# A change to a kernel

A Trainium2 kernel in raw Bass. Each change is traced through the code before it is run; then its result is given, and at the end why.

## The inputs

From the reference program:

~~~python
kernel_name = 'mk_cond_seq_d2_seqx_r4_11c476'
~~~

The reference program's inputs, by name, type and shape:

~~~text
x: float32 [64, 64, 256]
cond_1024: float32 [64, 256]
mask_BxSxSx11_ik0: int32 [64, 64, 64, 11]
L0_cond_W_self: float32 [256, 512]
L0_cond_b_self: float32 [256]
L0_cond_w_bias: float32 [11]
L0_cond_b_bias: float32 []
L0_cond_Wq: float32 [2, 256, 256]
L0_cond_bq: float32 [2, 256]
L0_cond_Wk: float32 [2, 256, 256]
L0_cond_bk: float32 [2, 256]
L0_cond_Wout: float32 [2, 16, 16, 256]
L0_cond_bout: float32 [2, 256]
L1_cond_Wqkv: float32 [256, 768]
L1_cond_bqkv: float32 [768]
L1_cond_Wproj: float32 [256, 256]
L1_cond_bproj: float32 [256]
L1_cond_W1: float32 [256, 1024]
L1_cond_b1: float32 [1024]
L1_cond_W2: float32 [1024, 256]
L1_cond_b2: float32 [256]
L1_cond_Wt: float32 [256, 1536]
L1_cond_bt: float32 [1536]
L1_cond_g1: float32 [256]
L1_cond_be1: float32 [256]
L1_cond_g2: float32 [256]
L1_cond_be2: float32 [256]
~~~

## The kernel

This version passes the check below. Parts that the changes do not touch are left out, as marked.

~~~python
from contextlib import ExitStack
import numpy as np
import concourse.bass as bass
import concourse.mybir as mybir
F32 = mybir.dt.float32
F32R = mybir.dt.float32r
I32 = mybir.dt.int32
ALU = mybir.AluOpType
ACT = mybir.ActivationFunctionType
AX = mybir.AxisListType
NB = 64
N = 64
T = NB * N
M = 20
L = 11
GB = 4
GT = GB * N
NG = NB // GB
NT = 2 * NG
NEG = -9000000000000000.0
EPS = 1e-05
VEC = {}
# ... lines 23 to 27 left out
NV = _at
ROWS = ("bself", "bo0", "bo1", "btg1", "bproj", "btg2", "b2")
HP = 32
VE = 4 * 17
TERMS = ((0, 0), (0, 1), (1, 0))
def build(nc, xT, x, adj, condT, wSx_in, wSq_in, wL0, wT, wA, wM1, wM2, vecs, rows, ident_in, out):
    def dram(name, shape):
        t = nc.dram_tensor(name, shape, F32)
        return t.ap() if hasattr(t, "ap") else t
# ... lines 37 to 39 left out
    with ctx:
        def sem(name):
            return ctx.enter_context(nc.semaphore(name))
        def sems(name, n):
            return [sem(f"{name}{i}") for i in range(n)]
        PS = ctx.enter_context(nc.psum_tensor("PS", [128, 8, 512], F32))
        def sb(name, shape, dt=F32, on=ctx):
            return on.enter_context(nc.sbuf_tensor(name, shape, dt))
# ... lines 48 to 52 left out
        X = sb("X", [128, NT, 256])
# ... lines 54 to 115 left out
        wqs = wQ[:, 0:1024].rearrange("p (j n) -> p j n", j=2)
        wAs = wQ[:, 0:2048].rearrange("p (j n) -> p j n", j=2)
        Vd1 = [wQ[:, 1088 * i:1088 * i + 1088].rearrange("p (b k e) -> p b k e", b=GB, k=8) for i in range(2)]
        wm1 = wms[:, 0:2048].rearrange("p (j n) -> p j n", j=2)
# ... lines 120 to 128 left out
        TP = Xw[:, 1536:2048].rearrange("p (c b) -> p c b", c=8)
# ... lines 130 to 134 left out
        d_ad = sem("d_ad")
        d_q, d_m1, d_m2 = (sems(n, 4) for n in ("d_q", "d_m1", "d_m2"))
        d_qb = sem("d_qb")
        d_x, d_xt, d_kd0, d_kd1, d_gt, d_gtm = (
            sems(n, k) for n, k in (("d_x", 3), ("d_xt", 2), ("d_kd0", 2), ("d_kd1", 2),
                                    ("d_gt", 2), ("d_gtm", 2)))
        s_qbm, s_qd, s_mod, s_gatem, s_self, s_tsf, s_K, s_V, s_Q, s_S, s_T, s_O = (
            sem(n) for n in ("s_qbm", "s_qd", "s_mod", "s_gatem", "s_self", "s_tsf", "s_K", "s_V", "s_Q", "s_S", "s_T", "s_O"))
        s_th, s_K1, s_Q1, s_V1, s_S1, s_T1, s_O1, s_R1, s_pj, s_m1, s_m2 = (
            sem(n) for n in ("s_th", "s_K1", "s_Q1", "s_V1", "s_S1", "s_T1", "s_O1", "s_R1", "s_pj", "s_m1", "s_m2"))
        s_warm, s_setup, s_wql, s_bo, s_si, s_silu, s_tp, s_ab, s_gs, s_qs = (
            sem(n) for n in ("s_warm", "s_setup", "s_wql", "s_bo", "s_si", "s_silu", "s_tp", "s_ab", "s_gs", "s_qs"))
        s_nz, s_sf, s_l2, s_l3, s_l4, s_bias, s_sb, s_mx, s_kr, s_rec, s_o, s_x1 = (
            sem(n) for n in ("s_nz", "s_sf", "s_l2", "s_l3", "s_l4", "s_bias", "s_sb", "s_mx", "s_kr", "s_rec", "s_o",
                             "s_x1"))
        s_bs, s_ba, s_be, s_xn, s_k1, s_m1x, s_d1, s_rc1, s_o1, s_y, s_gh, s_gl, s_y2 = (
            sem(n) for n in ("s_bs", "s_ba", "s_be", "s_xn", "s_k1", "s_m1x", "s_d1", "s_rc1", "s_o1", "s_y", "s_gh",
                             "s_gl", "s_y2"))
        s_ce, s_q4, s_wqh, s_adf, s_sfT, s_v0, s_q0, s_p, s_pt, s_wah, s_w1h, s_w2h = (
            sem(n) for n in ("s_ce", "s_q4", "s_wqh", "s_adf", "s_sfT", "s_v0", "s_q0", "s_p", "s_pt", "s_wah", "s_w1h", "s_w2h"))
        s_v1d = sem("s_v1d")
        d_t2 = sem("d_t2")
        s_hf, s_q1, s_v1, s_e1, s_pt1, s_ot, s_g = (
            sem(n) for n in ("s_hf", "s_q1", "s_v1", "s_e1", "s_pt1", "s_ot", "s_g"))
        s_half, s_sfh, s_sfl, s_zk, s_zv, s_vo, s_zk1, s_zv1, s_vo1, s_l1, s_sub, s_oa, s_us, s_u, s_wal, s_w1l, s_w2l = (
            sem(n) for n in ("s_half", "s_sfh", "s_sfl", "s_zk", "s_zv", "s_vo", "s_zk1", "s_zv1", "s_vo1", "s_l1", "s_sub", "s_oa", "s_us",
# ... lines 161 to 163 left out
        def v(name, c=0, w=1):
            a = VEC[name][0] + c
            return vec[:, a:a + w]
        def spread(ap, n):
            return ap.unsqueeze(len(ap.shape)).to_broadcast([*ap.shape, n])
        xTv = xT.rearrange("(c p) t -> p c t", p=128)
        xv = x.rearrange("(t p) f -> p t f", p=128)
        outv = out.rearrange("(t p) f -> p t f", p=128)
        adjv = adj.rearrange("(i p) c -> p i c", p=128)
        block = ctx.enter_context(nc.Block())
        def values_bank(g):
            return 2 if g == NG - 1 else 3
        def outputs_bank(g, i, r):
            return 2 * r if g == NG - 1 and i else 4 + 2 * i + r
        def turned_outputs_bank(g):
            return 2 if g == NG - 2 else 1
        def projection_bank(g):
            return 3 if g in (NG - 4, NG - 3) else 0
        def bank(g, q):
            return (q if q < 2 else 2 + q) if g == 0 else 4 + (q + 2) % 4
        @block.sync
        def _(e):
            def load_x(g):
                e.dma_start(xs[g % 3][:, :, :], xTv[:, :, g * GT:(g + 1) * GT]).then_inc(d_x[g % 3], 16)
            def load_adj(g):
                e.dma_start(ad[:, :, :], adjv[:, 2 * g:2 * g + 2, :]).then_inc(d_ad, 16)
            def load_query(g):
                q4 = qb_mem[g * GB:(g + 1) * GB, :].rearrange("(i b) f -> b i f", b=2)
                for b in range(2):
                    e.dma_start(qbt[64 * b:64 * b + 64, :, :], q4[b].unsqueeze(0).to_broadcast([64, 2, 256])
                                ).then_inc(d_qb, 16)
            def load_gate(g):
                q4 = gate_mem[g * GB:(g + 1) * GB, 0:512].rearrange("(i b) f -> b i f", b=2)
                for b in range(2):
                    e.dma_start(gt[g % 2][64 * b:64 * b + 64, :, :], q4[b].unsqueeze(0).to_broadcast([64, 2, 512])
                                ).then_inc(d_gt[g % 2], 16)
            def load_gate_mlp(g):
                q4 = gate_mem[g * GB:(g + 1) * GB, 512:1024].rearrange("(i b) f -> b i f", b=2)
                for b in range(2):
                    e.dma_start(gtm[g % 2][64 * b:64 * b + 64, :, :], q4[b].unsqueeze(0).to_broadcast([64, 2, 512])
                                ).then_inc(d_gtm[g % 2], 16)
            def store(g):
                for t in (2 * g, 2 * g + 1):
                    e.wait_ge(s_x3, t + 1)
                    e.dma_start(outv[:, t, :], X[:, t, :]).then_inc(d_out, 16)
            def gat(s):
# ... lines 210 to 213 left out
                    e.wait_ge(s_sf, 2 * s + 2)
                    load_query(s + 1)
                if 2 <= s <= NG + 1:
                    g = s - 2
                    if g == 2:
                        e.wait_ge(s_bo, 2)
                    if g == 3:
                        e.wait_ge(s_ab, 8)
                    e.dma_start(X[:, 2 * g:2 * g + 2, :], xv[:, 2 * g:2 * g + 2, :]).then_inc(d_xt[g % 2], 16)
                if 2 <= s < NG:
                    e.wait_ge(s_adf, s)
                    load_adj(s)
                if 1 <= s <= NG:
                    g = s - 1
                    e.wait_ge(s_kr, g // 2 + 1)
                    if g >= 2:
                        e.wait_ge(s_S, 2 * (g - 1))
                    if g < 2:
                        e.wait_ge(s_zk, 2)
                    for k in range(8):
                        e.dma_start(Kd0[g % 2][16 * k:16 * k + 16, :, :, 20 * (k % 4):20 * (k % 4) + 20].rearrange(
                            "p c b m -> p (c b) m"), Kr[16 * k:16 * k + 16, g % 2, :, :].rearrange(
                                "p c (b m) -> p (c b) m", m=M)).then_inc(d_kd0[g % 2], 16)
                if s == 1:
                    e.wait_ge(s_adf, 1)
                    load_adj(1)
                if 3 <= s < 7:
                    k = s - 3
                    if k == 0:
                        e.wait_ge(s_wql, 1)
                    e.dma_start(wAs[:, :, k * 256:(k + 1) * 256], wA[:, :, k * 256:(k + 1) * 256]).then_inc(d_q[k], 16)
                if s == 3:
                    e.wait_ge(s_gs, 2)
                    e.dma_start(gate_mem, gS).then_inc(d_gm, 16)
                if s == 5:
                    e.wait_ge(d_gm, 16)
            def scatter(g):
                if g == 0:
                    e.wait_ge(s_zk1, 2)
                if g >= 2:
                    e.wait_ge(s_S1, 2 * (g - 1))
                for k in range(8):
                    e.dma_start(Kd1[g % 2][16 * k:16 * k + 16, :, :, 64 * (k % 2):64 * (k % 2) + 64].rearrange(
                        "p c b k -> p (c b) k"), k1[g % 2][16 * k:16 * k + 16, :, :].rearrange(
                            "p c (b k) -> p (c b) k", k=N)).then_inc(d_kd1[g % 2], 16)
            def att(s):
                if 5 <= s <= NG + 2:
                    e.wait_ge(s_x2, s - 4)
                    load_gate(s - 3)
                if s < NG:
                    e.wait_ge(s_k1, s + 1)
                if 3 <= s < 7:
                    k = s - 3
                    e.dma_start(wm1[:, :, k * 256:(k + 1) * 256], wM1[:, :, k * 256:(k + 1) * 256]).then_inc(d_m1[k], 16)
                if 8 <= s < 12:
                    k = s - 8
                    e.dma_start(wm2[:, 2 * k:2 * k + 2, :], wM2[:, 2 * k:2 * k + 2, :]).then_inc(d_m2[k], 16)
                if s == 12 or s == 14:
                    load_gate_mlp(s // 2 - 6)
                if s < NG:
                    scatter(s)
                if s == 2:
                    e.wait_ge(s_x1, NT)
                    load_gate(0)
                    load_gate(1)
            def mlp(s):
                if s <= NG:
                    e.wait_ge(s_x3, 2 * (s - 2))
                    load_gate_mlp(s - 1)
                store(s - 2)
# ... lines 284 to 321 left out
        def _(e):
            def turn(out, x):
                return e.transpose(out, x, ident[:, :])
            def product(out, weights, acts, n):
                for j in range(n):
                    for p, q in TERMS:
                        last = e.matmul(out, weights(p, j), acts(q, j), start=j == 0 and p + q == 0,
                                        stop=j == n - 1 and p == 1)
                return last
# ... lines 331 to 343 left out
            def query_parts(g):
                for i in range(2):
                    for j in range(2):
                        for b in range(2):
                            k = GB * g + 2 * i + b
                            a = e.matmul(PS[64 * b:64 * b + 64, 4 + 2 * g + i, 0:256], spread(cT[:, j, k], N), wSq[:, j, :],
                                         start=j == 0, stop=j == 1)
                    a.then_inc(s_qd, 1)
            def all_query_parts():
                for j in range(2):
                    a = e.matmul(PS[0:64, 3, 0:256], cT[:, j, :], wSq[:, j, :], start=j == 0, stop=j == 1)
                a.then_inc(s_qbm, 1)
            def turn_features(g):
                e.wait_ge(s_sf, 2 * g + 2)
                if g == 0:
                    e.wait_ge(d_id, 16)
                else:
                    e.wait_ge(s_sfT, g)
                    e.wait_ge(s_kr, g // 2)
                for i in range(2):
                    for c in range(2):
                        a = turn(PS[:, 2, c * GT + i * 128:c * GT + (i + 1) * 128],
                                 sft[g % 4][:, i, c * 128:(c + 1) * 128])
                a.then_inc(s_tsf, 1)
            def keys(g):
                if g == 1:
                    e.wait_ge(d_gk, 16)
                e.wait_ge(s_sf, 2 * g + 2)
                e.wait_ge(s_sfT, g + 1)
                for dc in range(4):
                    for j in range(2):
                        a = e.matmul(PS[:, 1 + dc // 2, dc % 2 * 160:(dc % 2 + 1) * 160],
                                     wG[:, j, dc * 128:(dc + 1) * 128],
                                     sfT[:, j, :, :].rearrange("p g (b n) -> p (g b) n", n=N)[:, :, 0:M],
                                     start=j == 0, stop=j == 1)
                a.then_inc(s_K, 1)
# ... lines 380 to 393 left out
            def queries(g, d):
                if g == 0:
                    e.wait_ge(s_wql, 1)
                e.wait_ge(s_sfl, g + 1)
                if d and g % 2 == 0:
# ... lines 399 to 428 left out
            def weights_turned(g, i):
                e.wait_ge(s_p, 2 * g + i + 1)
                if i:
                    e.wait_ge(s_pt, 4 * g + 2)
                elif g:
                    e.wait_ge(s_o, 2 * g)
                p = t0[i][:, :, :, :].rearrange("p k h m -> p (k h m)")
                for r in range(2):
                    for c in range(4):
                        k = 4 * r + c
                        a = turn(PS[:, 6 + r, c * 128:(c + 1) * 128], p[:, k * 128:(k + 1) * 128])
                    a.then_inc(s_T, 1)
            def outputs(g, i):
# ... lines 442 to 445 left out
                if i == 0:
                    e.wait_ge(s_sb, 2 * g + 2)
                elif g == NG - 1:
                    e.wait_ge(s_k1, 2)
                    e.wait_ge(s_v1, 1)
                for r in range(2):
                    for c in range(4):
# ... lines 453 to 473 left out
            def gat(s):
# ... lines 475 to 494 left out
                if 1 <= s <= NG:
                    queries(s - 1, 0)
                if s % 2 == 0 and s < NG:
                    turn_features(s)
                if s == NG:
# ... lines 500 to 503 left out
                    queries(s - 1, 1)
                if s == NG:
                    turn_norm(1)
                if 0 <= a < NG:
                    outputs(a, 0)
                    weights_turned(a, 1)
                if s == 1:
                    modulation()
            def turn_norm(n):
                e.wait_ge(s_xn, 2 * n + 2)
                if n:
                    e.wait_ge(s_hf, n)
                    if n == NG + 2:
                        e.wait_ge(s_y, NG - 2)
                else:
                    e.wait_ge(s_v0, NG - 1)
                for i in range(2):
                    for c in range(2):
                        a = turn(PS[:, 3, c * GT + i * 128:c * GT + (i + 1) * 128], xn[n % 2][:, i, c * 128:(c + 1) * 128])
                a.then_inc(s_th, 1)
            def scores1(g, i):
                if i == 0:
                    e.wait_ge(s_q1, g + 1)
                    e.wait_ge(d_kd1[g % 2], 128 * (g // 2 + 1))
                    if g:
                        e.wait_ge(s_pt1, 2 * g)
                    else:
                        e.wait_ge(s_o, NT - 1)
                        e.wait_ge(s_pt, 4 * NG)
                else:
                    e.wait_ge(s_d1, 2 * g + 1)
                for c in range(2):
                    for b in range(2):
                        for r in range(4):
                            a = e.matmul(PS[64 * b:64 * b + 64, 4 + r, c * 128:(c + 1) * 128],
                                         q1[g % 2][32 * r:32 * r + 32, c, (2 * i + b) * N:(2 * i + b + 1) * N],
                                         Kd1[g % 2][32 * r:32 * r + 32, c, 2 * i + b, :], start=True, stop=True)
                a.then_inc(s_S1, 1)
            def keys1(g):
                e.wait_ge(s_hl, g + 1)
                if g == 0:
                    e.wait_ge(s_wal, 4)
                    e.wait_ge(s_q0, 2 * NG - 1)
                elif g >= 5:
                    e.wait_ge(s_y, g - 4)
                else:
                    e.wait_ge(s_k1, g)
                    if g == 2:
                        e.wait_ge(s_o, NT)
                for c in range(2):
                    a = product(PS[:, 0, c * GT:(c + 1) * GT],
                                lambda p, j: wAr[:, p, j, 256 + c * 128:256 + (c + 1) * 128],
                                lambda p, j: h[g % 2][:, p, j, :], 2)
                a.then_inc(s_K1, 1)
            def queries1(g):
                e.wait_ge(s_hl, g + 1)
                if g >= 3:
                    e.wait_ge(s_ot, g - 2)
                elif g:
                    e.wait_ge(s_q1, g)
                else:
                    e.wait_ge(s_q0, 2 * NG)
                for c in range(2):
                    a = product(PS[:, 1, c * GT:(c + 1) * GT], lambda p, j: wAr[:, p, j, c * 128:(c + 1) * 128],
                                lambda p, j: h[g % 2][:, p, j, :], 2)
                a.then_inc(s_Q1, 1)
            def values1(g):
                if g == 0:
                    e.wait_ge(s_v0, NG)
                elif g >= 2:
                    e.wait_ge(s_o1, 2 * (g - 1))
                else:
                    e.wait_ge(s_v1, 1)
                    e.wait_ge(s_o, NT)
                for i in range(2):
                    a = product(PS[:, 2, i * 256:(i + 1) * 256], lambda p, j: h[g % 2][:, p, j, i * 128:(i + 1) * 128],
                                lambda q, j: wAr[:, q, j, 768:1024], 2)
                a.then_inc(s_V1, 1)
            def weights_turned1(g, i):
                t = 2 * g + i
                e.wait_ge(s_e1, t + 1)
                if i == 0:
                    e.wait_ge(s_d1, t + 2)
                p = E1[i][:, :, :].rearrange("p h k -> p (h k)")
                for k in range(8):
                    a = turn(PS[:, 4 + 2 * i + k // 4, k % 4 * 128:(k % 4 + 1) * 128], p[:, k * 128:(k + 1) * 128])
                a.then_inc(s_T1, 1)
            def outputs1(g, i):
                t = 2 * g + i
                e.wait_ge(s_pt1, t + 1)
                if i == 0 and g < NG - 1:
                    e.wait_ge(s_v1, g + 2)
                    e.wait_ge(s_v1d, g + 1)
                else:
                    e.wait_ge(s_o1, t)
                if t == NT - 2:
                    e.wait_ge(s_ot, NG - 1)
                for p in range(8):
                    for q in range(4):
                        a = e.matmul(PS[32 * q:32 * q + 32, 2, 34 * p:34 * p + 34], PT1[i][:, p, 32 * q:32 * q + 32],
                                     Vd1[g % 2][:, 2 * i + q // 2, p, :], start=True, stop=True)
                a.then_inc(s_O1, 1)
            def turn_outputs(g):
                e.wait_ge(s_o1, 2 * g + 2)
                if g < NG - 2:
                    e.wait_ge(s_q1, g + 3)
                elif g == NG - 1:
                    e.wait_ge(s_g, 4)
                for i in range(2):
                    for c in range(2):
                        a = turn(PS[:, turned_outputs_bank(g), c * GT + i * 128:c * GT + (i + 1) * 128], o1[i][:, c * 128:(c + 1) * 128])
                a.then_inc(s_R1, 1)
            def projection(g):
                e.wait_ge(s_ol, g + 1)
                if g < NG - 4:
                    e.wait_ge(s_k1, g + 5)
                elif g == NG - 4:
                    e.wait_ge(s_hf, NG + 2)
                elif g == NG - 3:
                    e.wait_ge(s_y, g)
                elif g == NG - 2:
                    e.wait_ge(s_g, 2)
                else:
                    e.wait_ge(s_y2, 1)
                for i in range(2):
                    for j in range(2):
                        for p, q in TERMS:
                            a = e.matmul(PS[:, projection_bank(g), i * 256:(i + 1) * 256], oT[:, q, j, i * 128:(i + 1) * 128],
                                         wAr[:, p, j, 512:768], start=j == 0 and p + q == 0, stop=j == 1 and p == 1)
                a.then_inc(s_pj, 1)
            def att(s):
                a = s - 2
                scores1(a, 0)
                outputs1(a - 1, 0)
                if s < NG:
                    keys1(s)
                else:
                    hidden(0, 0)
                turn_norm(s + 1)
                scores1(a, 1)
                outputs1(a - 1, 1)
                queries1(s - 1)
                if s > 3:
                    values1(s - 1)
                weights_turned1(a, 0)
                weights_turned1(a, 1)
                if s == 3:
                    values1(s - 1)
                if a >= 2:
                    projection(a - 2)
                turn_outputs(a - 1)
            def hidden(g, q):
                if q == 0:
                    e.wait_ge(s_hl, NG + g + 1)
                    if g == 0:
                        e.wait_ge(s_w1l, 4)
                k = bank(g, q)
                if g:
                    if g == 1 and q < 2:
                        e.wait_ge(s_pt1, NT)
                    else:
                        e.wait_ge(s_g, 8 * (g - 1) + 2 * q + 2)
                elif q == 0:
                    e.wait_ge(s_y, NG - 4)
                elif q == 1:
                    e.wait_ge(s_ot, NG - 2)
                else:
                    e.wait_ge(s_pt1, NT - 1)
                for c in range(2):
                    m = 2 * q + c
                    a = product(PS[:, k, c * GT:(c + 1) * GT], lambda p, j: w1r[:, p, j, m * 128:(m + 1) * 128],
                                lambda p, j: h[g % 2][:, p, j, :], 2)
                a.then_inc(s_m1, 1)
            def second(g, i):
                if g == 0:
                    e.wait_ge(s_w2l, 4)
                e.wait_ge(s_gl, 4 * (g + 1))
                if g < 2 and i == 0:
                    e.wait_ge(s_y, NG - 1 + g)
                elif g < 1:
                    e.wait_ge(s_ot, NG)
                else:
                    e.wait_ge(s_y2, 2 * (g - 1) + i + 1)
                for j in range(8):
                    for p, q in TERMS:
                        a = e.matmul(PS[:, i, 0:256], g2[g % 2][:, q, j, i * 128:(i + 1) * 128], w2r[:, p, j, :],
                                     start=j == 0 and p + q == 0, stop=j == 7 and p == 1)
                a.then_inc(s_m2, 1)
            def mlp(s):
                if s < NG:
                    turn_norm(NG + s)
                for k in range(2):
                    if 1 <= s <= NG:
                        hidden(s - 1, 2 * k)
                        hidden(s - 1, 2 * k + 1)
                    if s >= 2:
                        second(s - 2, k)
# ... lines 701 to 711 left out
            for s in range(1, NG):
                gat(s)
            turn_norm(0)
            gat(NG)
            keys1(0)
# ... lines 717 to 777 left out
        def _(e):
# ... lines 779 to 791 left out
            def soften(g, i):
                t = 2 * g + i
                t3 = t0[i][:, :, :, 0:M]
                e.wait_ge(s_S, t + 1)
                e.wait_ge(s_bias, t + 1)
                e.tensor_tensor(t3, PS[:, 4:6, :].rearrange("p r (d x) -> p (r d) x", d=2)[:, :, 0:160].rearrange(
                    "p k (h m) -> p k h m", m=M), bias[g % 2][i][:, :, :].rearrange("p r (d m) -> p (r d) m", d=2)
                    .unsqueeze(2).to_broadcast([128, 4, 8, M]), ALU.add).then_inc(s_sb, 1)
                e.wait_ge(s_sb, t + 1)
                e.tensor_reduce(mx0[i][:, :], t3.rearrange("p k h m -> p (k h) m"), AX.X, ALU.max).then_inc(s_mx, 1)
            def weigh(g, i):
                t = 2 * g + i
                acc = PS[:, 4 + 2 * i:6 + 2 * i, 0:272].rearrange("p r (h e) -> p r h e", e=17)
                e.wait_ge(s_O, t + 1)
                e.reciprocal(rec0[i][:, :, :], acc[:, :, :, 16]).then_inc(s_rec, 1)
                e.wait_ge(s_rec, t + 1)
                e.tensor_tensor(o0[i][:, :, :, :].rearrange("p r d (h e) -> p r (d h) e", e=16), acc[:, :, :, 0:16],
                                spread(rec0[i][:, :, :], 16), ALU.mult).then_inc(s_o, 1)
# ... lines 810 to 822 left out
            def rectify(g, i):
                t = 2 * g + i
                e.wait_ge(s_u, t + 1)
                e.wait_ge(d_xt[g % 2], 16 * (g // 2 + 1))
                e.scalar_tensor_tensor(out=X[:, t, :], in0=u0[i][:, :], scalar=0.0, in1=X[:, t, :], op0=ALU.max,
                                       op1=ALU.add).then_inc(s_x1, 1)
            def keys(g):
                e.wait_ge(s_K, g // 2 + 1)
                for i in range(2):
                    if g >= 2:
                        e.wait_ge(d_kd0[i], 128 * (g // 2))
                for d in range(2):
                    a = e.tensor_tensor(Kr[:, :, 2 * d:2 * d + 2, :].rearrange("p g c x -> p c g x"),
                                        PS[:, 1 + d, 0:320].rearrange("p (c g x) -> p c g x", c=2, g=2),
                                        spread(spread(v("bk0", 2 * d, 2), 2), 80), ALU.add)
                a.then_inc(s_kr, 1)
# ... lines 839 to 871 left out
            def scales(n):
                e.wait_ge(s_tp, 2)
                A, B, gn, be, sh = ((mA1, mB1, "g1", "be1", 0), (mA2, mB2, "g2", "be2", 4))[n]
                e.tensor_scalar(TP[:, sh + 2:sh + 4, :], TP[:, sh + 2:sh + 4, :], 1.0, None, ALU.add).then_inc(s_ab, 1)
                e.wait_ge(s_ab, 4 * n + 1)
                e.tensor_tensor(A[:, :, :], TP[:, sh + 2:sh + 4, :], spread(v(gn, 0, 2), 64), ALU.mult).then_inc(s_ab, 1)
                e.tensor_tensor(B[:, :, :], TP[:, sh + 2:sh + 4, :], spread(v(be, 0, 2), 64), ALU.mult).then_inc(s_ab, 1)
                e.wait_ge(s_ab, 4 * n + 3)
                e.tensor_tensor(B[:, :, :], B[:, :, :], TP[:, sh:sh + 2, :], ALU.add).then_inc(s_ab, 1)
            def output_biases():
                e.tensor_tensor(boB[:, :], boB[:, :], boT[:, 0:256], ALU.add).then_inc(s_bo, 1)
                e.wait_ge(s_bo, 1)
                e.tensor_tensor(boB[:, :], boB[:, :], boT[:, 256:512], ALU.add).then_inc(s_bo, 1)
            def prepare():
                e.wait_ge(d_vec, 16)
                e.tensor_scalar(bqs[:, 0:4], v("bq0", 0, 4), 0.25, None, ALU.mult).then_inc(s_setup, 1)
                e.tensor_scalar(bqs[:, 4:6], v("bqkv", 0, 2), 0.25, None, ALU.mult).then_inc(s_setup, 1)
                e.wait_ge(s_ce, 1)
                e.tensor_scalar(cE, cE, 1.0, None, ALU.add).then_inc(s_si, 1)
                e.wait_ge(s_si, 1)
                e.reciprocal(cE, cE).then_inc(s_si, 1)
                e.wait_ge(s_si, 2)
                e.wait_ge(d_c, 16)
                e.tensor_tensor(cE, cE, cT, ALU.mult).then_inc(s_silu, 1)
            def gat(s):
# ... lines 897 to 902 left out
                if s == 1:
                    e.wait_ge(s_qbm, 1)
                    e.tensor_copy(qS, PS[0:64, 3, 0:256]).then_inc(s_qs, 1)
                    e.wait_ge(s_wqh, 1)
                    e.tensor_tensor(wqr[:, 1, :, :], wqs, wqr[:, 0, :, :], ALU.subtract).then_inc(s_wql, 1)
                    prepare()
                if 0 <= a < NG:
# ... lines 910 to 912 left out
                if s == 3 or s == 5:
                    scales((s - 3) // 2)
                if s == 7 or s == 9:
                    statistics((s - 7) // 2)
                if s == 11:
# ... lines 918 to 921 left out
                if s == 15:
# ... lines 923 to 927 left out
                    statistics(3)
                if s < NG and s % 2:
                    keys(s)
                if 1 <= a <= NG:
# ... lines 932 to 944 left out
            def statistics(n):
                g = n % NG
                for i in range(2):
                    if n < NG:
                        e.wait_ge(s_x1, 2 * g + i + 1)
                    else:
                        e.wait_ge(s_x2, g + 1)
                    e.bn_stats(st[i][:, :], X[:, 2 * g + i, :]).then_inc(s_bs, 1)
                for i in range(2):
                    e.wait_ge(s_bs, 2 * n + i + 1)
                    e.bn_aggr(mv[n % 2][:, i, :], st[i][:, :]).then_inc(s_ba, 1)
                e.wait_ge(s_ba, 2 * n + 2)
                e.tensor_scalar(mv[n % 2][:, :, 1], mv[n % 2][:, :, 1], EPS, None, ALU.add).then_inc(s_be, 1)
            def normalize(n):
                e.wait_ge(s_pw, n + 1)
                if n >= 2:
                    e.wait_ge(s_th, n - 1)
                for i in range(2):
                    e.tensor_scalar(xn[n % 2][:, i, :], X[:, 2 * (n % NG) + i, :], mv[n % 2][:, i, 0:1], rs[n % 2][:, i:i + 1],
                                    ALU.subtract, ALU.mult).then_inc(s_xn, 1)
            def scores_of():
                return PS[:, 4:8, 0:256].rearrange("p r (h k) -> p r h k", k=N)
            def by_row_tile(x):
                return x[:, :].rearrange("p (r h) -> p r h", r=4)
            def maximum(g, i):
                e.wait_ge(s_S1, 2 * g + i + 1)
                e.tensor_reduce(by_row_tile(mx1[i]), scores_of(), AX.X, ALU.max).then_inc(s_m1x, 1)
            def difference(g, i):
                e.wait_ge(s_m1x, 2 * g + i + 1)
                e.tensor_tensor(E1[i][:, :, :].rearrange("p (r h) k -> p r h k", r=4), scores_of(), spread(by_row_tile(mx1[i]), N),
                                ALU.subtract).then_inc(s_d1, 1)
            def keys1(g):
                e.wait_ge(s_K1, g + 1)
                if g >= 2:
                    e.wait_ge(d_kd1[g % 2], 128 * (g // 2))
                e.tensor_tensor(k1[g % 2][:, :, :], PS[:, 0, :].rearrange("p (c t) -> p c t", c=2),
                                spread(v("bqkv", 2, 2), GT), ALU.add).then_inc(s_k1, 1)
            def odd_values1(g):
                e.wait_ge(s_V1, g + 1)
                for o in range(2):
                    a = e.tensor_copy(
                        Vd1[g % 2][64 * o:64 * o + 64, 1:4:2, :, 17 * o:17 * o + 16],
                        PS[64:128, 2, :].rearrange("p (i x) -> p i x", i=2)[:, :, 128 * o:128 * o + 128]
                        .rearrange("p i (k e) -> p i k e", e=16))
                a.then_inc(s_v1d, 1)
            def weigh1(g, i):
                t = 2 * g + i
                acc = PS[:, 2, 0:272].rearrange("p (h e) -> p h e", e=17)
                e.wait_ge(s_O1, t + 1)
                e.reciprocal(rec1[i][:, :], acc[:, :, 16]).then_inc(s_rc1, 1)
                e.wait_ge(s_rc1, t + 1)
                e.tensor_tensor(o1[i][:, :].rearrange("p (h e) -> p h e", e=16), acc[:, :, 0:16],
                                spread(rec1[i][:, :], 16), ALU.mult).then_inc(s_o1, 1)
            def gate(g):
                e.wait_ge(s_pj, g + 1)
                e.wait_ge(d_gt[g % 2], 32 * (g // 2 + 1))
                if g:
                    e.wait_ge(s_x2, g)
                e.tensor_tensor(y1[:, :, :], PS[:, projection_bank(g), :].rearrange("p (i f) -> p i f", i=2), gt[g % 2][:, :, 0:256],
                                ALU.mult).then_inc(s_y, 1)
            def att(s):
                a = s - 2
                maximum(a, 0)
                difference(a, 0)
                weigh1(a - 1, 0)
                maximum(a, 1)
                if s == 3:
                    difference(a, 1)
                    weigh1(a - 1, 1)
                else:
                    weigh1(a - 1, 1)
                    difference(a, 1)
                if s < NG:
                    keys1(s)
                statistics(s + 2)
                if s == 3:
                    normalize(s + 2)
                    rectify(NG - 1, 0)
                    rectify(NG - 1, 1)
                    odd_values1(s - 1)
                else:
                    odd_values1(s - 1)
                    normalize(s + 2)
                if a >= 2:
                    gate(a - 2)
            def split_hidden(g, q):
                n = 4 * g + q
                if n == 0:
                    e.wait_ge(s_w2l, 4)
                e.wait_ge(s_g, 2 * n + 2)
                if g >= 2:
                    e.wait_ge(s_m2, 2 * (g - 1))
                elif g:
                    e.wait_ge(s_S1, NT)
                at = g2[g % 2]
# ... lines 1040 to 1146 left out
        def _(e):
            def exps(g, i):
                t3 = t0[i][:, :, :, 0:M].rearrange("p k h m -> p (k h) m")
                e.wait_ge(s_sub, 2 * g + i + 1)
                e.activation(t3, t3, ACT.Exp).then_inc(s_p, 1)
# ... lines 1152 to 1163 left out
            def queries(g, d):
                e.wait_ge(s_Q, 2 * g + d + 1)
                if g == 0:
                    e.wait_ge(s_setup, 4)
                for c in range(2):
                    a = e.activation(Q0[g % 2][:, d, c, :], PS[:, d, c * GT:(c + 1) * GT], ACT.Identity,
                                     bias=bqs[:, 2 * d + c:2 * d + c + 1], scale=0.25)
                a.then_inc(s_q0, 1)
            def weights_turned(g, i):
                for r in range(2):
                    e.wait_ge(s_T, 4 * g + 2 * i + r + 1)
                    e.activation(PT0[i][:, r, :], PS[:, 6 + r, :], ACT.Copy).then_inc(s_pt, 1)
            def features(g):
                e.wait_ge(s_tsf, g + 1)
                if g == 0:
                    e.wait_ge(d_vec, 16)
                for c in range(2):
                    a = e.activation(sfT[:, c, g % 2, :], PS[:, 2, c * GT:(c + 1) * GT], ACT.Identity, bias=v("bself", c))
                a.then_inc(s_sfT, 1)
            def labels(g):
                e.wait_ge(d_ad, 16 * (g + 1))
                if g:
                    e.wait_ge(s_l1, 2 * g)
                    e.wait_ge(s_l3, 2 * g)
                e.activation(adf[:, :, :], ad[:, :, :], ACT.Copy).then_inc(s_adf, 1)
            def gat(s):
                a = s - 2
                if 2 <= s < NG:
                    labels(s - 1)
                if s < NG and s % 2:
                    features(s)
                if s == 1:
# ... lines 1196 to 1218 left out
                if s == NG - 1:
                    labels(s)
                if s % 2 == 0 and 4 <= s < 12:
                    k = s // 2 - 2
                    e.wait_ge(d_q[k], 16)
                    e.activation(wAr[:, 0, :, k * 256:(k + 1) * 256], wAs[:, :, k * 256:(k + 1) * 256], ACT.Copy
                                 ).then_inc(s_wah, 1)
            def modulate(n):
                A, B = (mA1, mB1) if n < NG else (mA2, mB2)
                g = n % NG
                e.wait_ge(s_th, n + 1)
                if n == 0:
                    e.wait_ge(s_ab, 8)
                for c in range(2):
                    for b in range(GB):
                        k = g * GB + b
                        a = e.activation(hf[n % 2][:, c, b * N:(b + 1) * N], PS[:, 3, c * GT + b * N:c * GT + (b + 1) * N],
                                         ACT.Identity, bias=B[:, c, k:k + 1], scale=A[:, c, k:k + 1])
                a.then_inc(s_hf, 1)
            def exps1(g, i):
                e.wait_ge(s_d1, 2 * g + i + 1)
                e.activation(E1[i][:, :, :], E1[i][:, :, :], ACT.Exp).then_inc(s_e1, 1)
            def queries1(g):
                e.wait_ge(s_Q1, g + 1)
                for c in range(2):
                    a = e.activation(q1[g % 2][:, c, :], PS[:, 1, c * GT:(c + 1) * GT], ACT.Identity,
                                     bias=bqs[:, 4 + c:5 + c], scale=0.25)
                a.then_inc(s_q1, 1)
            def values1(g):
                e.wait_ge(s_V1, g + 1)
                if g == 0:
                    e.wait_ge(s_vo1, 2)
                for o in range(2):
                    for b in range(1 if g else 2):
                        a = e.activation(
                            Vd1[g % 2][64 * o:64 * o + 64, b:4:2, :, 17 * o:17 * o + 16],
                            PS[64 * b:64 * b + 64, 2, :].rearrange("p (i x) -> p i x", i=2)[:, :, 128 * o:128 * o + 128]
                            .rearrange("p i (k e) -> p i k e", e=16), ACT.Copy)
                a.then_inc(s_v1, 1)
            def weights_turned1(g, i):
                e.wait_ge(s_T1, 2 * g + i + 1)
                e.activation(PT1[i][:, :, :], PS[:, 4 + 2 * i:6 + 2 * i, :].rearrange("p r (k t) -> p (r k) t", t=128), ACT.Copy
                             ).then_inc(s_pt1, 1)
            def outputs1(g):
                e.wait_ge(s_R1, g + 1)
                if g:
                    e.wait_ge(s_ol, g)
                for c in range(2):
                    a = e.activation(oTf[:, c, :], PS[:, turned_outputs_bank(g), c * GT:(c + 1) * GT], ACT.Identity, bias=v("bqkv", 4 + c))
                a.then_inc(s_ot, 1)
            def att(s):
                a = s - 2
                exps1(a, 0)
                modulate(s + 1)
                if s == 3:
                    exps1(a, 1)
                    queries1(s - 1)
                else:
                    queries1(s - 1)
                    exps1(a, 1)
                weights_turned1(a, 0)
                weights_turned1(a, 1)
                values1(s - 1)
                outputs1(a - 1)
                if 4 <= s < 8:
                    k = s - 4
                    e.wait_ge(d_m1[k], 16)
                    e.activation(w1r[:, 0, :, k * 256:(k + 1) * 256], wm1[:, :, k * 256:(k + 1) * 256], ACT.Copy
                                 ).then_inc(s_w1h, 1)
                if 9 <= s < 13:
                    k = s - 9
                    e.wait_ge(d_m2[k], 16)
                    e.activation(w2r[:, 0, 2 * k:2 * k + 2, :], wm2[:, 2 * k:2 * k + 2, :], ACT.Copy).then_inc(s_w2h, 1)
            def gelus(g, q):
                n = 4 * g + q
                e.wait_ge(s_m1, n + 1)
                if n >= 2:
                    e.wait_ge(s_gl, n - 1)
                for c in range(2):
                    e.activation(g32[q % 2][:, c, :], PS[:, bank(g, q), c * GT:(c + 1) * GT], ACT.Gelu,
                                 bias=v("b1", 2 * q + c)).then_inc(s_g, 1)
            def mlp(s):
                if s < NG:
                    modulate(NG + s)
                if 1 <= s <= NG:
                    for q in range(4):
                        gelus(s - 1, q)
# ... lines 1306 to 1314 left out
            for s in range(1, NG):
                gat(s)
            modulate(0)
            gat(NG)
            modulate(1)
            queries1(0)
            modulate(2)
            exps(NG - 1, 0)
            values1(0)
            weights_turned(NG - 1, 0)
            exps(NG - 1, 1)
            weights_turned(NG - 1, 1)
            modulate(3)
            exps1(0, 0)
            queries1(1)
            exps1(0, 1)
            weights_turned1(0, 0)
            weights_turned1(0, 1)
            values1(1)
            for s in range(3, NG + 1):
                att(s)
            exps1(NG - 1, 0)
            exps1(NG - 1, 1)
            weights_turned1(NG - 1, 0)
            weights_turned1(NG - 1, 1)
            outputs1(NG - 2)
            for q in range(4):
                gelus(0, q)
            gelus(1, 0)
            modulate(NG + 2)
            gelus(1, 1)
            gelus(1, 2)
            outputs1(NG - 1)
            gelus(1, 3)
            modulate(NG + 3)
            for q in range(4):
                gelus(2, q)
            modulate(NG + 4)
            for q in range(4):
                gelus(3, q)
# ... lines 1355 to 1357 left out
        def _(e):
            def feature_halves(g):
                e.wait_ge(s_sfT, g + 1)
                if g:
                    e.wait_ge(s_Q, 2 * g)
                e.tensor_copy(sfr[:, 0, :, :], sfT[:, :, g % 2, :]).then_inc(s_sfh, 1)
                e.wait_ge(s_sfh, g + 1)
                e.tensor_tensor(sfr[:, 1, :, :], sfT[:, :, g % 2, :], sfr[:, 0, :, :], ALU.subtract).then_inc(s_sfl, 1)
            def label_products(g):
                for i in range(2):
                    t = 2 * g + i
                    e.wait_ge(s_adf, g + 1)
                    if t == 0:
                        e.wait_ge(d_vec, 16)
                    if t >= 2:
                        e.wait_ge(s_l2, t - 1)
                    e.tensor_tensor(tmp[i][:, :, :], adf[:, i, :].rearrange("p (m l) -> p m l", l=L),
                                    v("wb", 0, L).unsqueeze(1).to_broadcast([128, 40, L]), ALU.mult).then_inc(s_l1, 1)
            def difference(g, i):
                t3 = t0[i][:, :, :, 0:M].rearrange("p k h m -> p (k h) m")
                e.wait_ge(s_mx, 2 * g + i + 1)
                e.tensor_tensor(t3, t3, spread(mx0[i][:, :], M), ALU.subtract).then_inc(s_sub, 1)
# ... lines 1380 to 1393 left out
            def gat(s):
# ... lines 1395 to 1397 left out
                if 1 <= s <= NG:
                    label_products(s - 1)
                if s % 2 and 5 <= s < 13:
                    k = (s - 5) // 2
                    e.wait_ge(s_wah, k + 1)
                    e.tensor_tensor(wAr[:, 1, :, k * 256:(k + 1) * 256], wAs[:, :, k * 256:(k + 1) * 256],
                                    wAr[:, 0, :, k * 256:(k + 1) * 256], ALU.subtract).then_inc(s_wal, 1)
                if s == 13:
# ... lines 1406 to 1422 left out
            def root(n):
                e.wait_ge(s_be, n + 1)
                e.tensor_tensor(rs[n % 2][:, :], mv[n % 2][:, :, 1], half[:, :], ALU.pow).then_inc(s_pw, 1)
            def halves(n):
                e.wait_ge(s_hf, n + 1)
                if 2 <= n <= NG + 1:
                    e.wait_ge(s_V1, n - 1)
                e.tensor_copy(h[n % 2][:, 0, :, :], hf[n % 2][:, :, :]).then_inc(s_hh, 1)
                e.wait_ge(s_hh, n + 1)
                e.tensor_tensor(h[n % 2][:, 1, :, :], hf[n % 2][:, :, :], h[n % 2][:, 0, :, :], ALU.subtract).then_inc(s_hl, 1)
            def output_halves(g):
                e.wait_ge(s_ot, g + 1)
                if g:
                    e.wait_ge(s_pj, g)
                e.tensor_copy(oT[:, 0, :, :], oTf[:, :, :]).then_inc(s_oh, 1)
                e.wait_ge(s_oh, g + 1)
                e.tensor_tensor(oT[:, 1, :, :], oTf[:, :, :], oT[:, 0, :, :], ALU.subtract).then_inc(s_ol, 1)
            def bias(g):
                e.wait_ge(d_gt[g % 2], 32 * (g // 2 + 1))
                e.wait_ge(s_xn, 2 * g + 2)
                e.tensor_tensor(X[:, 2 * g:2 * g + 2, :], X[:, 2 * g:2 * g + 2, :], gt[g % 2][:, :, 256:512], ALU.add
                                ).then_inc(s_xb, 1)
            def residual(g):
                e.wait_ge(s_xb, g + 1)
                e.wait_ge(s_y, g + 1)
                e.tensor_tensor(X[:, 2 * g:2 * g + 2, :], X[:, 2 * g:2 * g + 2, :], y1[:, :, :], ALU.add
                                ).then_inc(s_x2, 1)
            def att(s):
                a = s - 2
                if 2 <= a <= NG + 1:
                    bias(a - 2)
                if s == 3:
                    root(s + 2)
                    halves(s + 1)
                else:
                    halves(s + 1)
                    root(s + 2)
                if 2 <= a <= NG + 1:
                    residual(a - 2)
                if 1 <= a <= NG:
                    output_halves(a - 1)
                if 4 <= s < 8:
                    k = s - 4
                    e.wait_ge(s_w1h, k + 1)
                    e.tensor_tensor(w1r[:, 1, :, k * 256:(k + 1) * 256], wm1[:, :, k * 256:(k + 1) * 256],
                                    w1r[:, 0, :, k * 256:(k + 1) * 256], ALU.subtract).then_inc(s_w1l, 1)
                if 9 <= s < 13:
                    k = s - 9
                    e.wait_ge(s_w2h, k + 1)
                    e.tensor_tensor(w2r[:, 1, 2 * k:2 * k + 2, :], wm2[:, 2 * k:2 * k + 2, :], w2r[:, 0, 2 * k:2 * k + 2, :],
                                    ALU.subtract).then_inc(s_w2l, 1)
            def bias2(g):
                for i in range(2):
                    t = 2 * g + i
                    e.wait_ge(d_gtm[g % 2], 32 * (g // 2 + 1))
                    e.wait_ge(s_xn, NT + 2 * g + 2)
                    e.tensor_tensor(X[:, t, :], X[:, t, :], gtm[g % 2][:, i, 256:512], ALU.add).then_inc(s_xb2, 1)
            def residual2(g):
                for i in range(2):
                    t = 2 * g + i
                    if t < NT - 1:
                        e.wait_ge(s_xb2, t + 1)
                        e.wait_ge(s_y2, t + 1)
                        e.tensor_tensor(X[:, t, :], X[:, t, :], y2[i][:, :], ALU.add).then_inc(s_x3, 1)
            def mlp(s):
                if s < NG:
                    halves(NG + s)
                bias2(s - 2)
                if s < NG - 1:
                    root(NG + s + 1)
                residual2(s - 2)
# ... lines 1494 to 1536 left out
def kernel(**inputs):
# ... lines 1538 to 1540 left out
    def chunks(w):
        return np.ascontiguousarray(w.reshape(-1, 128, w.shape[1]).transpose(1, 0, 2))
    def column(b):
        return b.reshape(-1, 128).T
    def heads(w):
        return w.reshape(-1, 4, 2, 2, 16).transpose(0, 2, 1, 3, 4).reshape(-1, 256)
# ... lines 1547 to 1557 left out
    wA = np.concatenate([heads(Wqkv[:, 0:256]), heads(Wqkv[:, 256:512]), a["L1_cond_Wproj"], wV], axis=1)
# ... lines 1559 to 1577 left out
    args = [nc.dram_tensor(k, w.shape, mybir.dt.from_np(w.dtype), kind="ExternalInput").ap() for k, w in arrays.items()]
    out = nc.dram_tensor("out_0", (T, 256), F32, kind="ExternalOutput").ap()
# ... lines 1580 to 1583 left out
~~~

## The check

Each version is built for the chip and then run in the instruction-level simulator with its race detector on. The run must end, and the outputs must be finite and agree with the reference within bounds. A version can fail by a data race, a semaphore race, a deadlock, NaN or inf, wrong values, a read of memory that it has not written, or a refusal by the build. The simulator fills memory that was never written with NaN and refuses most reads of bytes that still belong to an earlier tile.

## Change 1, to the kernel above

~~~diff
--- before.py
+++ after.py
@@ -179,6 +179,8 @@
             return 2 if g == NG - 2 else 1
         def projection_bank(g):
             return 3 if g in (NG - 4, NG - 3) else 0
+        def values1_bank(g):
+            return 3 if g >= 3 else 2
         def bank(g, q):
             return (q if q < 2 else 2 + q) if g == 0 else 4 + (q + 2) % 4
         @block.sync
@@ -223,6 +225,11 @@
                 if 2 <= s < NG:
                     e.wait_ge(s_adf, s)
                     load_adj(s)
+                if s % 2 and 3 <= s < 10:
+                    k = s // 2 - 1
+                    if k == 0:
+                        e.wait_ge(s_wql, 1)
+                    e.dma_start(wAs[:, :, k * 256:(k + 1) * 256], wA[:, :, k * 256:(k + 1) * 256]).then_inc(d_q[k], 16)
                 if 1 <= s <= NG:
                     g = s - 1
                     e.wait_ge(s_kr, g // 2 + 1)
@@ -237,11 +244,6 @@
                 if s == 1:
                     e.wait_ge(s_adf, 1)
                     load_adj(1)
-                if 3 <= s < 7:
-                    k = s - 3
-                    if k == 0:
-                        e.wait_ge(s_wql, 1)
-                    e.dma_start(wAs[:, :, k * 256:(k + 1) * 256], wA[:, :, k * 256:(k + 1) * 256]).then_inc(d_q[k], 16)
                 if s == 3:
                     e.wait_ge(s_gs, 2)
                     e.dma_start(gate_mem, gS).then_inc(d_gm, 16)
@@ -513,6 +515,9 @@
                 e.wait_ge(s_xn, 2 * n + 2)
                 if n:
                     e.wait_ge(s_hf, n)
+                    if 6 <= n <= NG + 2:
+                        e.wait_ge(s_v1, n - 2)
+                        e.wait_ge(s_v1d, n - 3)
                     if n == NG + 2:
                         e.wait_ge(s_y, NG - 2)
                 else:
@@ -570,13 +575,15 @@
             def values1(g):
                 if g == 0:
                     e.wait_ge(s_v0, NG)
-                elif g >= 2:
-                    e.wait_ge(s_o1, 2 * (g - 1))
+                elif g >= 3:
+                    e.wait_ge(s_hf, g + 3)
+                elif g == 2:
+                    e.wait_ge(s_o1, 2)
                 else:
                     e.wait_ge(s_v1, 1)
                     e.wait_ge(s_o, NT)
                 for i in range(2):
-                    a = product(PS[:, 2, i * 256:(i + 1) * 256], lambda p, j: h[g % 2][:, p, j, i * 128:(i + 1) * 128],
+                    a = product(PS[:, values1_bank(g), i * 256:(i + 1) * 256], lambda p, j: h[g % 2][:, p, j, i * 128:(i + 1) * 128],
                                 lambda q, j: wAr[:, q, j, 768:1024], 2)
                 a.then_inc(s_V1, 1)
             def weights_turned1(g, i):
@@ -633,18 +640,27 @@
                 a.then_inc(s_pj, 1)
             def att(s):
                 a = s - 2
-                scores1(a, 0)
-                outputs1(a - 1, 0)
+                if s == 3:
+                    outputs1(a - 1, 0)
+                    scores1(a, 0)
+                else:
+                    scores1(a, 0)
+                    outputs1(a - 1, 0)
+                if s > 3:
+                    turn_norm(s + 1)
                 if s < NG:
                     keys1(s)
                 else:
                     hidden(0, 0)
-                turn_norm(s + 1)
+                if s == 3:
+                    turn_norm(s + 1)
                 scores1(a, 1)
-                outputs1(a - 1, 1)
+                if s == 3:
+                    outputs1(a - 1, 1)
                 queries1(s - 1)
                 if s > 3:
                     values1(s - 1)
+                    outputs1(a - 1, 1)
                 weights_turned1(a, 0)
                 weights_turned1(a, 1)
                 if s == 3:
@@ -981,10 +997,12 @@
                                 spread(v("bqkv", 2, 2), GT), ALU.add).then_inc(s_k1, 1)
             def odd_values1(g):
                 e.wait_ge(s_V1, g + 1)
+                if g >= 3:
+                    e.wait_ge(s_O1, 2 * (g - 1))
                 for o in range(2):
                     a = e.tensor_copy(
                         Vd1[g % 2][64 * o:64 * o + 64, 1:4:2, :, 17 * o:17 * o + 16],
-                        PS[64:128, 2, :].rearrange("p (i x) -> p i x", i=2)[:, :, 128 * o:128 * o + 128]
+                        PS[64:128, values1_bank(g), :].rearrange("p (i x) -> p i x", i=2)[:, :, 128 * o:128 * o + 128]
                         .rearrange("p i (k e) -> p i k e", e=16))
                 a.then_inc(s_v1d, 1)
             def weigh1(g, i):
@@ -1012,18 +1030,18 @@
                     difference(a, 1)
                     weigh1(a - 1, 1)
                 else:
-                    weigh1(a - 1, 1)
                     difference(a, 1)
                 if s < NG:
                     keys1(s)
                 statistics(s + 2)
                 if s == 3:
                     normalize(s + 2)
+                    odd_values1(s - 1)
                     rectify(NG - 1, 0)
                     rectify(NG - 1, 1)
+                else:
                     odd_values1(s - 1)
-                else:
-                    odd_values1(s - 1)
+                    weigh1(a - 1, 1)
                     normalize(s + 2)
                 if a >= 2:
                     gate(a - 2)
@@ -1248,11 +1266,13 @@
                 e.wait_ge(s_V1, g + 1)
                 if g == 0:
                     e.wait_ge(s_vo1, 2)
+                if g >= 3:
+                    e.wait_ge(s_O1, 2 * (g - 1))
                 for o in range(2):
                     for b in range(1 if g else 2):
                         a = e.activation(
                             Vd1[g % 2][64 * o:64 * o + 64, b:4:2, :, 17 * o:17 * o + 16],
-                            PS[64 * b:64 * b + 64, 2, :].rearrange("p (i x) -> p i x", i=2)[:, :, 128 * o:128 * o + 128]
+                            PS[64 * b:64 * b + 64, values1_bank(g), :].rearrange("p (i x) -> p i x", i=2)[:, :, 128 * o:128 * o + 128]
                             .rearrange("p i (k e) -> p i k e", e=16), ACT.Copy)
                 a.then_inc(s_v1, 1)
             def weights_turned1(g, i):
@@ -1268,12 +1288,14 @@
                 a.then_inc(s_ot, 1)
             def att(s):
                 a = s - 2
-                exps1(a, 0)
-                modulate(s + 1)
                 if s == 3:
+                    exps1(a, 0)
+                    modulate(s + 1)
                     exps1(a, 1)
                     queries1(s - 1)
                 else:
+                    modulate(s + 1)
+                    exps1(a, 0)
                     queries1(s - 1)
                     exps1(a, 1)
                 weights_turned1(a, 0)
@@ -1327,10 +1349,10 @@
             modulate(3)
             exps1(0, 0)
             queries1(1)
+            values1(1)
             exps1(0, 1)
             weights_turned1(0, 0)
             weights_turned1(0, 1)
-            values1(1)
             for s in range(3, NG + 1):
                 att(s)
             exps1(NG - 1, 0)
~~~

### Trace

1. The diff in order.
- `values1_bank(g)` is new: bank 3 for g >= 3, else bank 2.
- SP `gat`: the wA chunk loads move from s = 3..6 to s = 3, 5, 7, 9, and ahead of the Kd0 scatter (wQ, d_q, s_wql).
- PE `turn_norm`: for 6 <= n <= NG+2 it also waits s_v1 >= n-2 and s_v1d >= n-3.
- PE `values1`: for g >= 3 it waits s_hf >= g+3 in place of s_o1, and writes the new bank.
- PE `att`: at s = 3 outputs1(0,0) goes ahead of scores1(1,0). For s > 3 turn_norm goes ahead of keys1, and outputs1(a-1,1) goes behind values1.
- DVE `odd_values1`: new bank and a wait on s_O1 for g >= 3.
- DVE `att`: weigh1(a-1,1) moves behind odd_values1 for s > 3; at s = 3 odd_values1 moves ahead of rectify.
- ACT `values1`: new bank and the s_O1 wait. ACT `att`: modulate goes first for s > 3. ACT prologue: values1(1) moves ahead of exps1(0,1).

2. The wA loads. With `k = s // 2 - 1`, s = 3, 5, 7, 9 give k = 0, 1, 2, 3, so all four chunks load once. ACT waits `d_q[k]` at s = 4, 6, 8, 10 and GpSimd waits `s_wah` k+1 at s = 5, 7, 9, 11. Each chunk is requested one trip before its reader. The `s_wql` wait still guards chunk 0, and SP's queue issues the later chunks after that wait. The count wait on each separate d_q[k] closes the read.

3. Does turn_norm reuse bank 3 safely after values1? At s = 5, n = 6: the previous values1 was g = 3. ACT's values1(3) brings s_v1 to 4 = n-2. DVE's odd copies start at g = 1 by their use, so odd_values1(3) brings s_v1d to 3 = n-3. At s = 16, n = 17, the waits are 15 and 14, covering g = 14. At n = 18 they are 16 and 15, covering g = 15. At s = 4, n = 5, nothing has been written to bank 3 by values1. The added waits close this direction.

4. Does values1 overwrite a norm still being read? values1(3) at s = 4 waits s_hf >= 6. modulate(n) increments to n+1, so this is modulate(5), the reader of turn_norm(5), issued in the same trip. For g = 15, s_hf >= 18 is modulate(17). Counts agree.

5. Is Vd1 overwritten early? values1(15) writes Vd1[1], last read by outputs1(13, *). Both evacuations wait `s_O1 >= 2*(g-1)` = 28, and outputs1(13,1) gives t+1 = 28. For g = 3 the wait is 4, given by outputs1(1,1). Closed on both engines.

6. Does a cycle arise at s = 4?
- PE: scores1(2,0), outputs1(1,0), turn_norm(5), keys1(4), scores1(2,1), queries1(3), values1(3), outputs1(1,1), weights_turned1(2,0), weights_turned1(2,1), projection(0), turn_outputs(1).
- turn_norm(5) needs s_xn 12 and s_hf 5, both from trip 3.
- ACT's modulate(5) then runs and frees values1(3).
- outputs1(1,1) needs s_o1 3, from weigh1(1,0), which DVE issues before maximum(2,1).
- weights_turned1(2,0) needs s_d1 6 and s_e1 5. DVE issues difference(2,1) before odd_values1(3).
- odd_values1(3) needs s_O1 4, and outputs1(1,1) does not depend on it.
No cycle. Trip 5 adds s_v1 4 and s_v1d 3, both reachable from trip 4.

7. Trip 3. outputs1(0,0) needs s_v1 2 and s_v1d 1 before scores1(1,0). DVE's odd_values1(2) needs V1 3, which PE issues after weights_turned1(1,0) and weights_turned1(1,1); these need s_d1 4 and s_e1 4, both earlier on their queues. rectify sits behind it, and SP's wait on `s_x1` NT holds only load_gate(0), load_gate(1), the first wM1 load, scatter(3) and later, which trip 3 does not need. No cycle in the printed lines. weigh1(0,1) stays ahead, so values1(2)'s s_o1 2 is met.

8. The ACT prologue now waits s_V1 2 before exps1(0,1). Whether PE issues values1(1) ahead of weights_turned1(0,1) lies in omitted lines 717 to 777. It is not guessed at.

9. Who else writes bank 3? `projection_bank(g)` returns 3 for g = 12 and 13. In PE `att(16)`, a = 14 and `projection(a - 2)` is projection(12). The same trip has already issued values1(15), now in bank 3. Question: what holds projection(12) until bank 3 has been copied out?
- projection(12) waits `s_ol >= 13`, from output_halves(12) in GpSimd's trip 15, which follows ACT outputs1(12) of trip 15.
- It waits `s_hf >= 18`, which is modulate(17), ACT's first job in trip 16.
Neither follows values1(15)'s evacuation. The s_v1 16 and s_v1d 15 waits exist only in turn_norm(18), not in projection.

10. Do intermediate PE waits order it?
- outputs1(13,1) waits s_pt1 28 and s_o1 27; weigh1(13,0) precedes odd_values1(15) on DVE.
- weights_turned1(14,0) waits s_e1 29 and s_d1 30; difference(14,1) also precedes odd_values1(15).
- weights_turned1(14,1) waits s_e1 30, from exps1(14,1).
ACT's order is exps1(14,1), weights_turned1(14,0), weights_turned1(14,1), values1(15), and the third of these waits s_T1 30. PE raises s_T1 to 30 with the instruction just before projection(12). So when projection(12) becomes ready, ACT still owes a PT1 copy of 1024 columns before reading bank 3. None of PE's waits covers that read.

11. The accesses overlap: projection(12) writes `PS[:, 3, 0:512]` on all partitions, while ACT reads the same bank, partitions 0 to 63, and DVE partitions 64 to 127. The Trainium skill's PSUM page says two engines in one bank and quadrant must be semaphore-guarded, and that a matmul with the first flag overwrites. In the passing version values1(15) sat in bank 2, so s_hf 18 alone freed bank 3 for projection. The move broke that assumption.

12. Ranking. The projection(12) write against the values1(15) reads is unordered on every schedule, and in likely timing the write lands first and also damages Vd1. The omitted PE prologue leaves a smaller possibility of a deadlock from step 8. Wrong values would be a consequence of the race, which the detector should meet first. The forecast is a data race on PSUM bank 3 in trip 16.

Verdict before the run: it fails with a data race (chance of passing: 5 in 100).

### Result

The version failed with a data race.

~~~text
PsumBankConflict: PSUM bank conflict (core 0): PE WRITE(PS) and the earlier DVE READ(PS) both use PSUM bank 3, partitions 64-95, and nothing orders them: the earlier instruction is DVE instruction #710 and engine PE is only synchronized with DVE instructions through #703.
Prior Instruction I-9954 : DVE TensorCopy out=[dt.float32@wQ_set+140641:[[2176, 64], [544, 2], [34, 8], [1, 16]]] in=[dt.float32@PS_set+263808:[[4096, 64], [256, 2], [1, 128]]]  update:S[s_v1d]++1
Current Instruction I-6354 :  PE Matmult wait:S[s_hf]>=18 out=[dt.float32@PS_set+1536:[[4096, 128], [1, 256]]] in=[dt.float32r@wAr_set+512:[[4096, 128], [1, 256]], dt.float32r@oT_set:[[1024, 128], [1, 128]]] start_tensor_calc=True stop_tensor_calc=False tile_size=(128, 128) tile_position=(0, 0) 
Prior Instruction Traceback:
  File 
~~~

## Trying a fix

Steps 9 to 11 found this. The PE write at PS+1536 is projection(12) with s_hf>=18. The earlier read, DVE #710, is odd_values1(15) with o=1 (PS+263808, bank 3), while PE is synchronized only through #703. The message cuts its traceback.

~~~diff
--- before.py
+++ after.py
@@ -627,4 +627,6 @@
                 elif g == NG - 4:
                     e.wait_ge(s_hf, NG + 2)
+                    e.wait_ge(s_v1, NG)
+                    e.wait_ge(s_v1d, NG - 1)
                 elif g == NG - 3:
                     e.wait_ge(s_y, g)
~~~

values1(15) raises s_v1 to 16 on ACT and odd_values1(15) raises s_v1d to 15, so both reads precede projection(12). Their inputs, s_V1 16, s_O1 28 and s_T1 30, come from PE work issued before projection(12), so no cycle appears in printed lines. projection(13) follows gate(12). Bank 2 stays ordered by turn_outputs. A conflict in the left-out tail after trip 16 remains the main risk. Chance of passing: 87 in 100.

The patched version passed the check.

The pass confirms that the two added waits close the reported race with no deadlock in the simulator; the patched version was not run on a chip. The patch cures the fault: `projection(12)` follows both evacuations of `values1(15)`. It gives up the overlap of `projection(12)`, and of PE work queued behind it, with those copies and with the PT1 copy that ACT still owes before them, and keeps the whole change. The forecast's risk in the left-out tail did not appear. Neither wait was tested alone.

## Why change 1 failed

The deciding rule, from the message and the Trainium skill's PSUM page: two engines in one bank and quadrant need an order. In the kernel before the change `values1(15)` used bank 2, so `projection(12)` needed to follow only the norm's reader, `modulate(17)`. `values1(14)` needs no further wait, since `turn_norm(17)` waits for both its copies. On a chip a collision returns wrong data and status 1004, and an early write would corrupt the values (not run).

The trace in hindsight. Step 9 decided it, by setting `projection_bank` beside the new bank; steps 10 and 11 confirmed that no PE wait covers the evacuation. One claim in step 12 does not hold for the reported pair: "in likely timing the write lands first". The message lists the DVE read as the earlier instruction; the order against ACT's read is not shown. Step 8 rested on left-out prologue lines. The failing run reached trip 16 with that prologue order, and the patched version ran to the end with it, so the feared deadlock did not occur in the simulator. Step 9 is wrong to say that the waits for s_v1 16 and s_v1d 15 exist only in `turn_norm(18)`: `outputs1(14, 0)` makes both, by `e.wait_ge(s_v1, g + 2)` and `e.wait_ge(s_v1d, g + 1)`. It does not order `projection(12)`, because PE's `att(16)` issues only `outputs1(13, 0)` and `outputs1(13, 1)`, and `outputs1(14, 0)` comes after that trip.

To carry over. When a value moves to another PSUM bank for a range of groups, list every other access to that bank in the value's quadrants, before the range, in its trips and after them, and check that each is ordered against the moved value's write and against its readers on all engines, not only against the bank's former reader.
